# A change to a kernel

A Trainium2 kernel in Tile. Each change is traced through the code before it is run; then its result is given, and at the end why.

## The inputs

From the reference program:

~~~python
kernel_name = 'mk_conv_preact_d2_conv_nchw256_0e73cd'
~~~

The reference program's inputs, by name, type and shape:

~~~text
x: float32 [2, 256, 128, 128]
L0_conv_off_w1: float32 [18, 256, 3, 3]
L0_conv_def_w1: float32 [256, 1, 3, 3]
L0_conv_bw1: float32 [256]
L0_conv_bb1: float32 [256]
L0_conv_off_w2: float32 [18, 256, 3, 3]
L0_conv_def_w2: float32 [256, 1, 3, 3]
L0_conv_bw2: float32 [256]
L0_conv_bb2: float32 [256]
L0_conv_off_w3: float32 [18, 256, 3, 3]
L0_conv_def_w3: float32 [256, 1, 3, 3]
L0_conv_bw3: float32 [256]
L0_conv_bb3: float32 [256]
L0_conv_conv_w: float32 [256, 256, 1, 1]
L0_conv_conv_b: float32 [256]
L0_conv_n1_w: float32 [256]
L0_conv_n1_b: float32 [256]
L0_conv_n2_w: float32 [256]
L0_conv_n2_b: float32 [256]
L0_conv_mlp_w1: float32 [512, 256]
L0_conv_mlp_b1: float32 [512]
L0_conv_mlp_w2: float32 [256, 512]
L0_conv_mlp_b2: float32 [256]
L1_conv_weight: float32 [256, 256, 3, 3]
L1_conv_bias: float32 [256]
L1_conv_Wp: float32 [1]
L1_conv_Wn: float32 [1]
~~~

## The kernel

This version passes the check below. Parts that the changes do not touch are left out, as marked.

~~~python
# ... lines 1 to 3 stand in the diff
from concourse import mybir
from concourse._compat import with_exitstack
from concourse.masks import make_identity
F32 = mybir.dt.float32
I32 = mybir.dt.int32
U32 = mybir.dt.uint32
AF = mybir.ActivationFunctionType
ALU = mybir.AluOpType
AX = mybir.AxisListType
PSUM = bass.MemoryType.PSUM
DRAM = bass.MemoryType.DRAM
P = 128
W = 128
C = 256
KC = C // P
HID = 512
MC = HID // P
R = 4
NG = R * W
DILS = (1, 9, 12)
NTAP = 27
NOFF = 2 * NTAP
NZ = NTAP * 18
ZG = 8
ZRING = 40
LN_EPS = 1e-6
GN_EPS = 1e-5
REACH = 3
LIMIT = float(REACH)
RI, CI = 2, 10
TR, TC = RI + 2 * REACH, CI + 2 * REACH
NT = -(-(W + 2 * REACH) // CI)
WT = NT * CI + 2 * REACH
AO = 9
# ... lines 38 to 44 stand in the diff
THR_HI = 3277.0 / 2.0**16
THR_LO = THR - THR_HI
THR_HALF_ULP = 2.0**-29
@with_exitstack
def conv_preact_kernel(ctx: ExitStack, tc: tile.TileContext, t: dict, out: bass.AP):
    nc = tc.nc
    x = t["x"]
    NB, _, H, _ = x.shape
    HW = H * W
    NGRP = H // R
    NR = (H + 2 * REACH) // RI
    HT = NR * RI + 2 * REACH
    const = ctx.enter_context(tc.tile_pool(name="const", bufs=1))
# ... lines 58 to 61 left out
    mhalf = const.tile([P, NG // 32], F32, name="mhalf")
    nc.vector.memset(mhalf, -0.5)
    mean_w = const.tile([P, P], F32, name="mean_w")
    nc.vector.memset(mean_w, 1.0 / C)
    def load(name, shape, src):
        tl = const.tile(shape, F32, name=name)
        nc.sync.dma_start(tl, src)
        return tl
    gmask = load("gmask", [P, P], t["gmask"])
    convw = load("convw", [P, KC, C], t["convw"].rearrange("(k p) o -> p k o", p=P))
    w1 = load("w1", [P, KC, HID], t["w1"].rearrange("(k p) o -> p k o", p=P))
    w2 = load("w2", [P, MC, C], t["w2"].rearrange("(k p) o -> p k o", p=P))
    defw = load("defw", [P, KC, NTAP], t["defw"].rearrange("(k p) t -> p k t", p=P))
    bw = load("bw", [P, 3, KC], t["bw"])
    bb = load("bb", [P, 3, KC], t["bb"])
    b1 = load("b1", [P, MC], t["b1"])
    b2 = load("b2", [P, KC], t["b2"])
    convb = load("convb", [P, KC], t["convb"])
    n1w = load("n1w", [P, KC], t["n1w"])
    n1b = load("n1b", [P, KC], t["n1b"])
    n2w = load("n2w", [P, KC], t["n2w"])
    n2b = load("n2b", [P, KC], t["n2b"])
    l1b = load("l1b", [P, KC], t["l1b"])
    def dram(name, shape):
        return [scratch.tile(shape, F32, name=f"{name}{b}", tag=f"{name}{b}") for b in range(NB)]
    table = dram("table", [HT * WT, C])
    NPAIR = H // RI + 1
    hats = dram("hats", [NOFF // 6, NPAIR, NH, RI * W])
    offd = dram("offd", [H, W, NOFF])
    g12d = dram("g12d", [C, HW])
    x1d = dram("x1d", [C, HW])
    yd = scratch.tile([3, C, HW], F32, name="yd")
    stats2 = [
        const.tile([P, KC, NGRP, 6], F32, name=f"stats2_{b}", tag=f"stats2_{b}") for b in range(NB)
    ]
    def group_norm(stats, name, psum):
# ... lines 98 to 100 left out
        mean = const.tile([P, KC], F32, name=f"{name}_mean", tag=f"{name}_mean")
        rstd = const.tile([P, KC], F32, name=f"{name}_rstd", tag=f"{name}_rstd")
        pm = psum()
        nc.tensor.matmul(pm[:, 0:KC], lhsT=gmask, rhs=mv[:, :, 0], start=True, stop=True)
        nc.vector.tensor_copy(mean, pm[:, 0:KC])
        d = small.tile([P, KC], F32, name="gnd", tag="gnd")
        nc.vector.tensor_tensor(d, mv[:, :, 0], mean, ALU.subtract)
        nc.vector.tensor_tensor(d, d, d, ALU.mult)
        nc.vector.tensor_tensor(d, d, mv[:, :, 1], ALU.add)
        pv = psum()
        nc.tensor.matmul(pv[:, 0:KC], lhsT=gmask, rhs=d, start=True, stop=True)
        var = small.tile([P, KC], F32, name="gnvar", tag="gnvar")
        nc.vector.tensor_scalar(var, pv[:, 0:KC], GN_EPS, None, ALU.add)
# ... lines 114 to 120 stand in the diff
    amax = const.tile([P, NB * (H // ZG)], F32, name="amax")
    def phase_a(b, pool, psum, k):
        mean, rstd = gn1[b]
        tv = table[b].rearrange("(y x) c -> y x c", x=WT)
        zero = k["zero"]
        for y0, y1 in ((0, 2 * REACH), (2 * REACH + H, HT)):
            for yy in range(y0, y1):
                for x0 in range(0, WT, P):
                    n = min(P, WT - x0)
                    nc.sync.dma_start(tv[yy, x0 : x0 + n, :], zero[0:n])
        for x0, x1 in ((0, 2 * REACH), (2 * REACH + W, WT)):
            for xx in range(x0, x1):
                nc.sync.dma_start(tv[2 * REACH : 2 * REACH + H, xx, :], zero[0:H])
        zr = k["zr"]
        def columns(g):
            xt = pool.tile([P, KC, R, W], F32, name="xa", tag="xa", bufs=3)
            nc.sync.dma_start(
                xt, x[b].rearrange("(k p) h w -> p k h w", p=P)[:, :, g * R : (g + 1) * R, :]
            )
            for c in range(KC):
                normalise(xt[:, c], xt[:, c], mean[:, c : c + 1], rstd[:, c : c + 1])
            ts = pool.tile([P, R, C], F32, name="ts", tag="ts", bufs=2)
            for h in range(R // 2):
                tp = psum.tile([P, 512], F32, name="tpa", tag="tp", bufs=2)
                for j in range(2):
                    for c in range(KC):
                        nc.tensor.transpose(
                            tp[:, (j * KC + c) * P : (j * KC + c + 1) * P],
                            xt[:, c, 2 * h + j, :],
                            ident,
                        )
                nc.scalar.copy(ts[:, 2 * h : 2 * h + 2, :].rearrange("p r c -> p (r c)"), tp)
            nc.sync.dma_start(
                tv[2 * REACH + g * R : 2 * REACH + (g + 1) * R, 2 * REACH : 2 * REACH + W, :]
# ... lines 155 to 157 left out
            for r in range(R):
                pz = psum.tile([P, 512], F32, name="pz", tag="pz", bufs=2)
                for c in range(KC):
                    nc.tensor.matmul(
                        pz[:, 0:NZ],
                        lhsT=xt[:, c, r, :],
# ... lines 164 to 167 left out
                (nc.scalar.copy if r % 2 else nc.vector.tensor_copy)(
                    zr[:, (g * R + r) % ZRING, :], pz[:, 0:NZ]
                )
        def offsets(G):
            po = psum.tile([P, 512], F32, name="po", tag="po", bufs=1)
            pov = po[:, 0 : ZG * NOFF].rearrange("p (r n) -> p r n", n=NOFF)
            todo = []
            for br, dil in enumerate(DILS):
                for tap in (4, 0, 1, 2, 3, 5, 6, 7, 8):
                    ky, kx = tap // 3 - 1, tap % 3 - 1
                    y = max(G * ZG, -ky * dil)
                    y1 = min((G + 1) * ZG, H - ky * dil)
                    while y < y1:
                        s = (y + ky * dil) % ZRING
                        n = min(y1 - y, ZRING - s)
                        todo.append((br, tap, k["dxs"].index(kx * dil), y - G * ZG, s, n))
                        y += n
            for i, (br, tap, dx, r0, s, n) in enumerate(todo):
                z0 = (br * 9 + tap) * 18
                nc.tensor.matmul(
                    pov[:, r0 : r0 + n, br * 18 : br * 18 + 18],
# ... lines 189 to 191 left out
                    stop=i == len(todo) - 1,
# ... lines 193 to 207 left out
        def make_hats(g, offs, r0):
            pp = psum.tile([P, 512], F32, name="pp", tag="pp", bufs=1)
            for r in range(R):
                nc.tensor.transpose(pp[0:NOFF, r * W : (r + 1) * W], offs[:, r0 + r, :], ident)
            pl = k["planes"][g % 2]
            nc.vector.tensor_copy(pl[0:NOFF, :], pp[0:NOFF, :])
            for q in range(NOFF // 6):
                ph = psum.tile([P, 512], F32, name="ph", tag="ph", bufs=2)
                nc.tensor.matmul(
                    ph[0:NH],
                    lhsT=k["hatw"][0:NPLANE, q * NH : (q + 1) * NH],
# ... lines 219 to 222 left out
                hb = pool.tile([P, NG], F32, name="hb", tag="hb", bufs=4)
                nc.scalar.activation(hb[0:NH], ph[0:NH], AF.Abs)
                nc.vector.tensor_scalar(hb[0:NH], hb[0:NH], 1.0, 1.0, ALU.min, ALU.subtract)
                odd = pair_parity(q)
                r = 0
                while r < R:
                    j, i = divmod(g * R + r + odd, RI)
                    n = RI - i if i else (R - r) // RI * RI or R - r
                    if n < RI:
                        nc.sync.dma_start(
                            hats[b][q, j, :, i * W : (i + n) * W],
                            hb[0:NH, r * W : (r + n) * W],
                        )
                    else:
                        nc.sync.dma_start(
                            hats[b][q, j : j + n // RI].rearrange("j h n -> h j n"),
                            hb[0:NH, r * W : (r + n) * W].rearrange(
                                "h (j n) -> h j n", n=RI * W
# ... lines 241 to 244 left out
        for g in range(NGRP):
            columns(g)
            while G < H // ZG and min(H - 1, G * ZG + ZG - 1 + max(DILS)) < (g + 1) * R:
                offs = offsets(G)
                for j in range(ZG // R):
                    make_hats(G * (ZG // R) + j, offs, j * R)
                G += 1
    with ExitStack() as actx:
        psum = actx.enter_context(tc.tile_pool(name="ps_a", bufs=1, space=PSUM))
        def gps():
            return psum.tile([P, 512], F32, name="gnps", tag="tp", bufs=2)
        ap = actx.enter_context(tc.tile_pool(name="apool", bufs=1))
        dxs = sorted({d * s for d in DILS for s in (-1, 0, 1)})
        k = {
            "dxs": dxs,
            "zero": ap.tile([P, C], F32, name="zero"),
            "wz": ap.tile([P, KC, NZ], F32, name="wz"),
            "shift": ap.tile([P, len(dxs), P], F32, name="shift"),
            "hatw": ap.tile([P, NOFF // 6 * NH], F32, name="hatw"),
            "zr": ap.tile([P, ZRING, NZ], F32, name="zr"),
            "planes": [ap.tile([P, NG], F32, name=f"planes{i}") for i in range(2)],
# ... lines 266 to 272 left out
        XT = min(4, NGRP)
        for b in range(NB):
            stats = ap.tile([P, KC, NGRP, 6], F32, name=f"stats1_{b}", tag=f"stats1_{b}")
            for c in range(KC):
                for g0 in range(0, NGRP, XT):
                    xt = ap.tile([P, XT * NG], F32, name="xt", tag="xt", bufs=3)
                    nc.sync.dma_start(
                        xt,
                        x[b, c * P : (c + 1) * P].rearrange("p h w -> p (h w)")[
                            :, g0 * NG : (g0 + XT) * NG
                        ],
                    )
                    for j in range(XT):
                        nc.vector.bn_stats(stats[:, c, g0 + j, :], xt[:, j * NG : (j + 1) * NG])
            gn1.append(group_norm(stats, f"gn1_{b}", gps))
        for b in range(NB):
            phase_a(b, ap, psum, k)
    far = small.tile([P, 1], F32, name="far", tag="far")
    nc.vector.tensor_reduce(far, amax, AX.X, ALU.max)
    farall = small.tile([P, 1], F32, name="farall", tag="farall")
    nc.gpsimd.partition_all_reduce(farall, far, P, bass.bass_isa.ReduceOp.max)
# ... lines 294 to 464 stand in the diff
                    (hy, 0, [[0, TC], [3 * HP, TR]]),
                    (hx, 3 * TR * HP, [[3 * HP, TC], [0, TR]]),
                ):
# ... lines 468 to 505 stand in the diff
                tap = (ky + 1) * 3 + kx + 1
                x0, x1 = max(0, -REACH - kx * dil), min(W, W + REACH - kx * dil)
                u0 = x0 + kx * dil + REACH
                w = defw[:, c, br * 9 + tap : br * 9 + tap + 1]
# ... lines 510 to 580 stand in the diff
        dw = pool.tile([P, NTAP, C], F32, name="dw", tag="dw", bufs=1)
        nc.sync.dma_start(dw, t["defwt"].partition_broadcast(P))
        with tc.For_i(0, H, 1) as y:
            of = pool.tile([P, NOFF], F32, name="of", tag="of", bufs=1)
            nc.sync.dma_start(of, offd[b][bass.ds(y, 1)].rearrange("a w n -> w (a n)"))
            yb = pool.tile([P, NTAP], F32, name="yb", tag="yb", bufs=1)
            nc.sync.dma_start(
                yb, t["ybase"][bass.ds(y, 1)].rearrange("a n -> (a n)").partition_broadcast(P)
            )
            def tmp(name, n=2 * NTAP, dt=F32):
                return pool.tile([P, n], dt, name=name, tag=name, bufs=1)
            pos, ints, fl, gt, om = tmp("pos"), tmp("ints", dt=I32), tmp("fl"), tmp("gt"), tmp("om")
            ov = of.rearrange("p (b c k) -> p c b k", b=3, c=2)
            for c, src in ((0, yb), (1, xbase)):
                nc.vector.tensor_tensor(
                    pos[:, c * NTAP : (c + 1) * NTAP].rearrange("p (b k) -> p b k", k=9),
                    ov[:, c],
                    src.rearrange("p (b k) -> p b k", k=9),
                    ALU.add,
                )
            for c, hi in ((0, H), (1, W)):
# ... lines 602 to 606 left out
            nc.vector.tensor_tensor(fl, fl, gt, ALU.subtract)
            nc.vector.tensor_tensor(pos, pos, fl, ALU.subtract)
            nc.vector.tensor_scalar(om, pos, -1.0, 1.0, ALU.mult, ALU.add)
            wt, at = tmp("wt", 4 * NTAP), tmp("at", 4 * NTAP, U32)
            xi = gt[:, 0:NTAP]
            for dy, wy in ((0, om), (1, pos)):
                for dx, wx in ((0, om), (1, pos)):
                    s = slice((2 * dy + dx) * NTAP, (2 * dy + dx + 1) * NTAP)
                    nc.vector.tensor_tensor(
                        wt[:, s], wy[:, 0:NTAP], wx[:, NTAP : 2 * NTAP], ALU.mult
                    )
                    nc.vector.tensor_scalar(
                        xi, fl[:, NTAP : 2 * NTAP],
                        float((2 * REACH + dy) * WT + 2 * REACH + dx), None, ALU.add,
                    )
                    nc.vector.scalar_tensor_tensor(
                        at[:, s], fl[:, 0:NTAP], float(WT), xi, ALU.mult, ALU.add
                    )
            acc = pool.tile([P, 3, C], F32, name="acc", tag="acc", bufs=1)
            nc.vector.memset(acc, 0.0)
            for tap in range(NTAP):
                s = pool.tile([P, C], F32, name="s", tag="s", bufs=2)
                for j in range(4):
                    G = pool.tile([P, C], F32, name="G", tag="G", bufs=8)
                    i = j * NTAP + tap
                    nc.gpsimd.indirect_dma_start(
                        out=G,
                        out_offset=None,
                        in_=table[b],
                        in_offset=bass.IndirectOffsetOnAxis(ap=at[:, i : i + 1], axis=0),
                    )
                    w = wt[:, i : i + 1]
                    if j == 0:
                        nc.vector.tensor_scalar(s, G, w, None, ALU.mult)
                    else:
                        nc.vector.scalar_tensor_tensor(s, G, w, s, ALU.mult, ALU.add)
                nc.vector.tensor_tensor(s, s, dw[:, tap, :], ALU.mult)
                nc.vector.tensor_tensor(acc[:, tap // 9, :], acc[:, tap // 9, :], s, ALU.add)
# ... lines 645 to 664 stand in the diff
            pool = bctx.enter_context(tc.tile_pool(name="gpool", bufs=1))
            for b in range(NB):
                sample_any(b, pool, psum)
    with cmp.Else():
        with ExitStack() as bctx:
            psum = bctx.enter_context(tc.tile_pool(name="ps_b", bufs=1, space=PSUM))
            pool = bctx.enter_context(tc.tile_pool(name="bpool", bufs=1))
# ... lines 672 to 690 stand in the diff
        scale = []
        for name in ("wp", "wn"):
            s = pool.tile([P, 1], F32, name=name, tag=name, bufs=1)
            nc.sync.dma_start(s, t[name].partition_broadcast(P))
            scale.append(s)
        wp, wn = scale
        nc.vector.tensor_scalar(wn, wn, -1.0, None, ALU.mult)
        def col(name):
            return pool.tile([P, 1], F32, name=name, tag=name, bufs=1)
        own, m, mh, ml, pr, er, z, nc_ = (
            col(f"q_{i}") for i in ("own", "m", "mh", "ml", "pr", "er", "z", "nc")
        )
# ... lines 703 to 705 left out
        nc.gpsimd.partition_all_reduce(m, own, P, bass.bass_isa.ReduceOp.max)
        def ts(dst, a, s1, op0, s2=None, op1=None):
            nc.vector.tensor_scalar(dst, a, s1, s2, op0, *(() if op1 is None else (op1,)))
        ts(mh, m, 4097.0, ALU.mult)
        nc.vector.tensor_tensor(ml, mh, m, ALU.subtract)
        nc.vector.tensor_tensor(mh, mh, ml, ALU.subtract)
        nc.vector.tensor_tensor(ml, m, mh, ALU.subtract)
        ts(pr, m, THR, ALU.mult)
        nc.vector.scalar_tensor_tensor(er, mh, THR_HI, pr, ALU.mult, ALU.subtract)
        nc.vector.scalar_tensor_tensor(er, mh, THR_LO, er, ALU.mult, ALU.add)
        nc.vector.scalar_tensor_tensor(er, ml, THR_HI, er, ALU.mult, ALU.add)
        nc.vector.scalar_tensor_tensor(er, ml, THR_LO, er, ALU.mult, ALU.add)
        nc.vector.scalar_tensor_tensor(er, m, THR_HALF_ULP, er, ALU.mult, ALU.add)
        ts(z, m, 0.0, ALU.is_equal)
        nc.vector.tensor_tensor(pr, pr, z, ALU.add)
        ts(nc_, er, -1.0, ALU.mult)
        for k in range(KC):
            for tap in range(9):
                w = wq[:, k, tap, :]
                up = pool.tile([P, C], F32, name="up", tag="up", bufs=1)
                ts(up, w, pr, ALU.subtract, er, ALU.is_ge)
                dn = pool.tile([P, C], F32, name="dn", tag="dn", bufs=1)
                ts(dn, w, pr, ALU.add, nc_, ALU.is_le)
                ts(up, up, wp, ALU.mult)
                nc.vector.scalar_tensor_tensor(w, dn, wn, up, ALU.mult, ALU.add)
        return wq
    def phase_c(b, pool, psum, cring, wq):
        mean, rstd = group_norm(
            stats2[b], f"gn2_{b}", lambda: psum.tile([P, 512], F32, name="gnps", tag="gn", bufs=2)
        )
        xv = x1d[b].rearrange("(k p) (h w) -> p k h w", p=P, w=W)
        ov = out[b].rearrange("(k p) h w -> p k h w", p=P)
        for g in range(NGRP):
            lo, hi = max(0, g * R - 1), min(H, g * R + R + 1)
            xl = pool.tile([P, KC, R + 2, W], F32, name="xl", tag="xl", bufs=3)
            r0, n = lo - (g * R - 1), hi - lo
            for k in range(KC):
                nc.sync.dma_start(xl[:, k, r0 : r0 + n, :], xv[:, k, lo:hi, :])
            xc = cring[g % len(cring)]
            for k in range(KC):
                normalise(
                    xc[:, k, r0 : r0 + n, 1 : 1 + W],
                    xl[:, k, r0 : r0 + n, :],
                    mean[:, k : k + 1],
                    rstd[:, k : k + 1],
# ... lines 751 to 753 left out
            if g == NGRP - 1:
                nc.vector.memset(xc[:, :, R + 1, :], 0.0)
            for m in range(KC):
                pc = psum.tile([P, 512], F32, name="pc", tag="pc", bufs=4)
                i = 0
                for k in range(KC):
                    for ky in range(3):
                        for kx in range(3):
                            nc.tensor.matmul(
                                pc,
                                lhsT=wq[:, k, ky * 3 + kx, m * P : (m + 1) * P],
                                rhs=xc[:, k, ky : ky + R, kx : kx + W],
# ... lines 766 to 769 left out
                o = pool.tile([P, NG], F32, name="o", tag="o", bufs=3)
                nc.vector.scalar_tensor_tensor(
                    o,
                    pc,
                    l1b[:, m : m + 1],
                    xl[:, m, 1 : 1 + R, :].rearrange("p r w -> p (r w)"),
                    ALU.add,
                    ALU.add,
                )
                nc.sync.dma_start(
                    ov[:, m, g * R : (g + 1) * R, :].rearrange("p r w -> p (r w)"), o
                )
    with ExitStack() as cctx:
        psum = cctx.enter_context(tc.tile_pool(name="ps_c", bufs=1, space=PSUM))
        cp = cctx.enter_context(tc.tile_pool(name="cpool", bufs=1))
        cring = [
            cp.tile([P, KC, R + 2, W + 2], F32, name=f"cring{i}", tag=f"cring{i}")
            for i in range(3)
        ]
        for xc in cring:
            nc.vector.memset(xc[:, :, :, 0:1], 0.0)
            nc.vector.memset(xc[:, :, :, W + 1 : W + 2], 0.0)
        wq = quantise(cp)
        for b in range(NB):
            phase_c(b, cp, psum, cring, wq)
def kernel(**inputs):
    import concourse.bacc as bacc
    import numpy as np
    from concourse.bass_utils import run_bass_kernel_spmd
    a = {k: np.asarray(v) for k, v in inputs.items()}
    x = a["x"]
    H = x.shape[2]
    l0 = {k[len("L0_conv_") :]: v for k, v in a.items() if k.startswith("L0_conv_")}
    def per_channel(v):
        return v.reshape(-1, P).T
    offw = np.stack([l0[f"off_w{i}"].reshape(9, 2, C, 9) for i in (1, 2, 3)])
# ... lines 806 to 817 left out
    for br, dil in enumerate(DILS):
# ... lines 819 to 869 left out
~~~

## The check

Each version is built for the chip and then run in the instruction-level simulator with its race detector on. The run must end, and the outputs must be finite and agree with the reference within bounds. A version can fail by a data race, a semaphore race, a deadlock, NaN or inf, wrong values, a read of memory that it has not written, or a refusal by the build. The simulator fills memory that was never written with NaN and refuses most reads of bytes that still belong to an earlier tile. Tile gives a tile its slot at its first write; tiles of one tag take their slots in the order in which the code first writes them, while other ready work may be reordered; a deadlock over slots is found when the kernel is built. The race detector takes semaphore waits and drains, with what follows from them, as order. Queue order serves between TensorE's matmuls and transposes, except in the row-tile case below; on another engine it does not order a compute instruction's write after an earlier compute instruction's read, whatever the distance. It also counts as data races, when nothing orders them, two engines on one PSUM bank and 32-partition quadrant, reads included; two matmuls from different row tiles of one tiling mode into one bank and quadrant; and two Pool instructions in which different Q7 cores both read or both write the same 16 partitions, the cores being counted from each operand's start partition. A wait on an engine's compute instruction covers its earlier compute instructions. Most reads of SBUF or PSUM bytes last written under another tensor's name are refused, padding included.

## Change 1, to the kernel above

~~~diff
--- before.py
+++ after.py
@@ -1,3 +1,4 @@
+from collections import deque
 from contextlib import ExitStack
 import concourse.bass as bass
 import concourse.tile as tile
@@ -38,7 +39,11 @@
 WA = 2 * 12 + W
 NH = 3 * (TR + TC)
 RINGS = (12, 28, 32)
-PASSES = ((2,), (1, 0))
+BRS = (0, 1, 2)
+VBUFS = 7
+PEAK = 3
+GAP = 2
+LAG = 5
 XCLS = (0, 1, 2, 8, 9)
 NPLANE = NOFF + RI + len(XCLS) + 1
 THR = 13421773.0 / 2.0**28
@@ -114,7 +119,7 @@
         nc.gpsimd.tensor_tensor(rstd, var, mhalf[:, 0:KC], ALU.pow)
         return mean, rstd
     def normalise(dst, src, mean, rstd):
-        nc.vector.tensor_scalar(dst, src, mean, rstd, ALU.subtract, ALU.mult)
+        return nc.vector.tensor_scalar(dst, src, mean, rstd, ALU.subtract, ALU.mult)
     def pair_parity(q):
         return (REACH + (q % 3 - 1) * DILS[q // 3]) % RI
     gn1 = []
@@ -294,171 +299,214 @@
     flag = const.tile([P, 1], I32, name="flag")
     nc.vector.tensor_scalar(flag, farall, LIMIT, None, ALU.is_gt)
     beyond = nc.values_load(flag[0:1, 0:1], min_val=0, max_val=1)
+    def free(ins):
+        return ins
     class Tail:
-        def __init__(self, b, pool, psum):
-            self.b, self.pool, self.psum = b, pool, psum
-            self.sums = {}
-        def normalised(self, v):
-            pool, psum = self.pool, self.psum
-            pm = psum.tile([P, 512], F32, name="lnm", tag="st", bufs=2)
+        def __init__(self, pool, psum, pin):
+            self.pool, self.psum, self.pin = pool, psum, pin
+            self.waiting, self.running = deque(), []
+            self.now = self.last = 0
+            self.read = set()
+        def begin(self, chain, wait):
+            self.waiting.append([self.now + wait, chain, 0, 1])
+        def may(self, item):
+            others = sum(r[2] for r in self.running if r is not item)
+            if self.running and item is not self.running[0]:
+                young = others - self.running[0][2] + item[3]
+                return young <= VBUFS - PEAK and others + item[3] <= VBUFS
+            return others + item[3] <= VBUFS
+        def advance(self):
+            self.now += 1
+            w = self.waiting
+            if w and w[0][0] <= self.now and self.last + GAP <= self.now and self.may(w[0]):
+                self.running.append(w.popleft())
+                self.last = self.now
+            for item in list(self.running):
+                if item[0] <= self.now and self.may(item):
+                    item[2] = item[3]
+                    n = next(item[1], None)
+                    if n is None:
+                        self.running.remove(item)
+                    else:
+                        n, hold = n if isinstance(n, tuple) else (n, item[2])
+                        item[0], item[2], item[3] = self.now + n, min(hold, item[2]), hold
+        def tile(self, name, tag="v", bufs=VBUFS):
+            return self.pool.tile([P, KC, NG], F32, name=name, tag=tag, bufs=bufs)
+        def bank(self, name):
+            return self.psum.tile([P, 512], F32, name=name, tag="tl", bufs=4)
+        def matmul(self, out, pairs):
+            n = len(pairs)
+            for i, (w, v) in enumerate(pairs):
+                self.pin(
+                    nc.tensor.matmul(out, lhsT=w, rhs=v, start=i == 0, stop=i == n - 1)
+                )
+        def normalised(self, dst, src, what=None, hold=1):
+            pool, pin = self.pool, self.pin
+            pm = self.bank("lnm")
+            self.matmul(pm, [(mean_w, src[:, c, :]) for c in range(KC)])
             for c in range(KC):
-                nc.tensor.matmul(
-                    pm, lhsT=mean_w, rhs=v[:, c, :], start=c == 0, stop=c == KC - 1
-                )
-            for c in range(KC):
-                nc.vector.tensor_tensor(v[:, c, :], v[:, c, :], pm, ALU.subtract)
-            sq = pool.tile([P, KC, NG], F32, name="sq", tag="sq", bufs=2)
-            nc.scalar.activation(sq, v, AF.Square)
-            pv = psum.tile([P, 512], F32, name="lnv", tag="st", bufs=2)
-            for c in range(KC):
-                nc.tensor.matmul(
-                    pv, lhsT=mean_w, rhs=sq[:, c, :], start=c == 0, stop=c == KC - 1
-                )
+                pin(nc.vector.tensor_tensor(dst[:, c, :], src[:, c, :], pm, ALU.subtract))
+            self.read.add(what)
+            yield 3
+            sq = self.tile("sq", "sq", 2)
+            pin(nc.scalar.activation(sq, dst, AF.Square))
+            yield 1
+            pv = self.bank("lnv")
+            self.matmul(pv, [(mean_w, sq[:, c, :]) for c in range(KC)])
             rs = pool.tile([P, NG], F32, name="rs", tag="rs", bufs=2)
-            nc.vector.transpose(rs, pv)
+            pin(nc.vector.transpose(rs, pv))
             ve = pool.tile([P, NG // 32], F32, name="ve", tag="ve", bufs=2)
-            nc.vector.tensor_scalar(
-                ve, rs.rearrange("p (n i) -> p n i", i=32)[:, :, 0], LN_EPS, None, ALU.add
+            pin(
+                nc.vector.tensor_scalar(
+                    ve, rs.rearrange("p (n i) -> p n i", i=32)[:, :, 0], LN_EPS, None, ALU.add
+                )
             )
             nc.gpsimd.tensor_tensor(ve, ve, mhalf, ALU.pow)
-            nc.vector.transpose(rs, ve.unsqueeze(2).broadcast_to([P, NG // 32, 32]))
+            yield 2, hold
+            pin(nc.vector.transpose(rs, ve.unsqueeze(2).broadcast_to([P, NG // 32, 32])))
             for c in range(KC):
-                nc.vector.tensor_tensor(v[:, c, :], v[:, c, :], rs, ALU.mult)
-        def branch(self, br, g, y):
-            b, pool = self.b, self.pool
+                pin(nc.vector.tensor_tensor(dst[:, c, :], dst[:, c, :], rs, ALU.mult))
+        def branch(self, b, br, g, y):
+            pin = self.pin
             cols = slice(g * NG, (g + 1) * NG)
-            self.normalised(y)
-            ge = pool.tile([P, KC, NG], F32, name="ge", tag="ge", bufs=2)
+            gv = g12d[b].rearrange("(k p) f -> p k f", p=P)[:, :, cols]
+            v = self.tile(f"v{br}")
+            yield from self.normalised(v, y, (b, br, g), 1 + br)
+            if br != 0:
+                other = self.tile("other")
+                nc.sync.dma_start(other, gv)
+            if br == 2:
+                xn = self.tile("xn")
+                nc.sync.dma_start(
+                    xn, x[b].rearrange("(k p) h w -> p k (h w)", p=P)[:, :, cols]
+                )
+            yield 3
             for c in range(KC):
-                nc.scalar.activation(
-                    ge[:, c, :], y[:, c, :], AF.Gelu,
-                    scale=bw[:, br, c : c + 1], bias=bb[:, br, c : c + 1],
+                pin(
+                    nc.scalar.activation(
+                        v[:, c, :], v[:, c, :], AF.Gelu,
+                        scale=bw[:, br, c : c + 1], bias=bb[:, br, c : c + 1],
+                    )
                 )
             if br == 2:
-                nc.sync.dma_start(g12d[b].rearrange("(k p) f -> p k f", p=P)[:, :, cols], ge)
-            elif br == 0:
-                self.sums[g] = self.mix(g, ge)
-            else:
-                S = self.sums.pop(g)
-                g12 = pool.tile([P, KC, NG], F32, name="g12", tag="g12", bufs=2)
-                nc.sync.dma_start(g12, g12d[b].rearrange("(k p) f -> p k f", p=P)[:, :, cols])
-                nc.vector.tensor_tensor(S, S, ge, ALU.add)
-                nc.vector.tensor_tensor(S, S, g12, ALU.add)
-                self.finish(g, S)
-        def mix(self, g, ge):
-            pool, psum = self.pool, self.psum
-            mean, rstd = gn1[self.b]
-            xn = pool.tile([P, KC, NG], F32, name="xn", tag="xn", bufs=2)
+                mean, rstd = gn1[b]
+                for c in range(KC):
+                    pin(normalise(xn[:, c], xn[:, c], mean[:, c : c + 1], rstd[:, c : c + 1]))
+            yield 1
+            if br == 2:
+                yield 2
+                yield from self.finish(b, g, v, other, xn)
+                return
+            if br == 1:
+                pin(nc.vector.tensor_tensor(v, v, other, ALU.add))
+            nc.sync.dma_start(gv, v)
+        def finish(self, b, g, S, other, xn):
+            pin = self.pin
+            for m in range(KC):
+                pc = self.bank("pc1")
+                self.matmul(
+                    pc, [(convw[:, c, m * P : (m + 1) * P], xn[:, c, :]) for c in range(KC)]
+                )
+                pin(
+                    nc.vector.scalar_tensor_tensor(
+                        S[:, m, :], pc, convb[:, m : m + 1], S[:, m, :], ALU.add, ALU.add
+                    )
+                )
+            pin(nc.vector.tensor_tensor(S, S, other, ALU.add))
+            yield 4, 1
+            yield from self.normalised(S, S)
+            yield 3
+            for c in range(KC):
+                pin(
+                    nc.scalar.activation(
+                        S[:, c, :], S[:, c, :], AF.Identity,
+                        scale=n1w[:, c : c + 1], bias=n1b[:, c : c + 1],
+                    )
+                )
+            yield 1, 3
+            hT = []
+            for m in range(MC):
+                if m % KC == 0:
+                    hT.append(self.tile("hT"))
+                hp = self.bank("hp")
+                self.matmul(hp, [(w1[:, c, m * P : (m + 1) * P], S[:, c, :]) for c in range(KC)])
+                pin(
+                    nc.scalar.activation(
+                        hT[-1][:, m % KC, :], hp, AF.Gelu, bias=b1[:, m : m + 1]
+                    )
+                )
+                yield 1
+            for m in range(KC):
+                h2 = self.bank("h2")
+                self.matmul(
+                    h2,
+                    [
+                        (w2[:, c, m * P : (m + 1) * P], hT[c // KC][:, c % KC, :])
+                        for c in range(MC)
+                    ],
+                )
+                pin(
+                    nc.vector.scalar_tensor_tensor(
+                        S[:, m, :], h2, b2[:, m : m + 1], S[:, m, :], ALU.add, ALU.add
+                    )
+                )
+                yield 1, 3 if m < KC - 1 else 1
+            yield 3, 2
+            xr = self.tile("xr")
             nc.sync.dma_start(
-                xn,
-                x[self.b].rearrange("(k p) h w -> p k (h w)", p=P)[:, :, g * NG : (g + 1) * NG],
+                xr, x[b].rearrange("(k p) h w -> p k (h w)", p=P)[:, :, g * NG : (g + 1) * NG]
             )
+            yield from self.normalised(S, S, hold=2)
             for c in range(KC):
-                normalise(xn[:, c], xn[:, c], mean[:, c : c + 1], rstd[:, c : c + 1])
-            S = pool.tile([P, KC, NG], F32, name="S", tag="S", bufs=4)
-            for m in range(KC):
-                pc = psum.tile([P, 512], F32, name="pc1", tag="mm", bufs=2)
-                for c in range(KC):
-                    nc.tensor.matmul(
-                        pc,
-                        lhsT=convw[:, c, m * P : (m + 1) * P],
-                        rhs=xn[:, c, :],
-                        start=c == 0,
-                        stop=c == KC - 1,
-                    )
-                nc.vector.scalar_tensor_tensor(
-                    S[:, m, :], pc, convb[:, m : m + 1], ge[:, m, :], ALU.add, ALU.add
-                )
-            return S
-        def finish(self, g, S):
-            b, pool, psum = self.b, self.pool, self.psum
-            xr = pool.tile([P, KC, NG], F32, name="xr", tag="xr", bufs=1)
-            nc.sync.dma_start(
-                xr,
-                x[b].rearrange("(k p) h w -> p k (h w)", p=P)[:, :, g * NG : (g + 1) * NG],
-            )
-            self.normalised(S)
+                pin(
+                    nc.scalar.activation(
+                        xr[:, c, :], xr[:, c, :], AF.Identity, bias=n2b[:, c : c + 1]
+                    )
+                )
+            yield 2
             for c in range(KC):
-                nc.scalar.activation(
-                    S[:, c, :], S[:, c, :], AF.Identity,
-                    scale=n1w[:, c : c + 1], bias=n1b[:, c : c + 1],
-                )
-            hT = pool.tile([P, MC, NG], F32, name="hT", tag="hT", bufs=1)
-            for m in range(MC):
-                hp = psum.tile([P, 512], F32, name="hp", tag="mm", bufs=2)
-                for c in range(KC):
-                    nc.tensor.matmul(
-                        hp,
-                        lhsT=w1[:, c, m * P : (m + 1) * P],
-                        rhs=S[:, c, :],
-                        start=c == 0,
-                        stop=c == KC - 1,
-                    )
-                nc.scalar.activation(hT[:, m, :], hp, AF.Gelu, bias=b1[:, m : m + 1])
-            for m in range(KC):
-                h2 = psum.tile([P, 512], F32, name="h2", tag="mm", bufs=2)
-                for c in range(MC):
-                    nc.tensor.matmul(
-                        h2,
-                        lhsT=w2[:, c, m * P : (m + 1) * P],
-                        rhs=hT[:, c, :],
-                        start=c == 0,
-                        stop=c == MC - 1,
-                    )
-                nc.vector.scalar_tensor_tensor(
-                    S[:, m, :], h2, b2[:, m : m + 1], S[:, m, :], ALU.add, ALU.add
-                )
-            self.normalised(S)
-            for c in range(KC):
-                nc.scalar.activation(
-                    xr[:, c, :], xr[:, c, :], AF.Identity, bias=n2b[:, c : c + 1]
-                )
-                nc.vector.scalar_tensor_tensor(
-                    S[:, c, :], S[:, c, :], n2w[:, c : c + 1], xr[:, c, :], ALU.mult, ALU.add
-                )
-                nc.vector.bn_stats(stats2[b][:, c, g, :], S[:, c, :])
+                pin(
+                    nc.vector.scalar_tensor_tensor(
+                        S[:, c, :], S[:, c, :], n2w[:, c : c + 1], xr[:, c, :], ALU.mult, ALU.add
+                    )
+                )
+                pin(nc.vector.bn_stats(stats2[b][:, c, g, :], S[:, c, :]))
             nc.sync.dma_start(
                 x1d[b].rearrange("(k p) f -> p k f", p=P)[:, :, g * NG : (g + 1) * NG], S
             )
-    def sample_near(b, pool, psum, k):
-        tail = Tail(b, pool, psum)
-        th, hh = table[b].tensor, hats[b].tensor
-        t_off, h_off = table[b].offset, hats[b].offset
+    def sample_near(pool, psum, k):
+        pin = tc.keep_in_program_order
+        tail = Tail(pool, psum, pin)
         HP = RI * W
-        units = [(brs, Rt, br) for brs in PASSES for Rt in range(NR) for br in brs]
-        xts, built, begun = {}, {}, {br: set() for br in range(3)}
-        done = dict.fromkeys(range(3), 0)
-        def load_tiles(brs, Rt):
-            parts = []
-            for t0 in range(0, NT, NT // 2):
-                xt = pool.tile([P, NT // 2, C], F32, name="xs", tag="xs", bufs=3)
-                for T in range(NT // 2):
-                    src = bass.AP(
-                        th,
-                        t_off + (Rt * RI * WT + (t0 + T) * CI) * C,
-                        [[C, TC], [WT * C, TR], [1, C]],
-                    )
-                    nc.sync.dma_start(xt[:, T, :], src)
-                parts.append(xt)
-            xts[brs, Rt] = parts
+        units = [(b, Rt, br) for b in range(NB) for Rt in range(NR) for br in BRS]
+        xts, hbs, owners, begun = {}, {}, {}, set()
+        done = {(b, br): 0 for b in range(NB) for br in BRS}
+        def load_tiles(b, Rt):
+            xts[b, Rt] = []
+            for T in range(NT):
+                xt = pool.tile([P, C], F32, name="xs", tag="xs", bufs=20)
+                src = bass.AP(
+                    table[b].tensor,
+                    table[b].offset + (Rt * RI * WT + T * CI) * C,
+                    [[C, TC], [WT * C, TR], [1, C]],
+                )
+                nc.sync.dma_start(xt, src)
+                xts[b, Rt].append(xt)
         def valid(Rt, br, ky):
             s0 = Rt * RI - REACH - ky * DILS[br]
             i0, i1 = max(0, -s0), min(RI, H - s0)
             return (i0, i1) if i0 < i1 else None
-        def build(u):
-            brs, Rt, br = units[u]
-            dil = DILS[br]
-            A = k["A"][u % len(k["A"])]
-            for ky in (-1, 0, 1):
-                v = valid(Rt, br, ky)
-                if v is None:
-                    continue
-                i0, i1 = v
+        def taps(u):
+            return [ky for ky in (-1, 0, 1) if valid(units[u][1], units[u][2], ky)]
+        def load_hats(u):
+            b, Rt, br = units[u]
+            for ky in taps(u):
+                i0, i1 = valid(Rt, br, ky)
                 j, i = divmod(
-                    Rt * RI - REACH - ky * dil + i0 + pair_parity(br * 3 + ky + 1), RI
+                    Rt * RI - REACH - ky * DILS[br] + i0 + pair_parity(br * 3 + ky + 1), RI
                 )
                 assert i == i0
-                base = h_off + ((br * 3 + ky + 1) * NPAIR + j) * NH * HP
+                base = hats[b].offset + ((br * 3 + ky + 1) * NPAIR + j) * NH * HP
                 hy = pool.tile([P, 3, HP], F32, name="hy", tag="hy", bufs=3)
                 hx = pool.tile([P, 3, HP], F32, name="hx", tag="hx", bufs=3)
                 for h, start, dims in (
@@ -468,38 +516,42 @@
                     if i1 - i0 == RI:
                         nc.sync.dma_start(
                             h.rearrange("p t n -> p (t n)"),
-                            bass.AP(hh, base + start, dims + [[1, 3 * HP]]),
+                            bass.AP(hats[b].tensor, base + start, dims + [[1, 3 * HP]]),
                         )
                     else:
                         for tap in range(3):
                             nc.sync.dma_start(
                                 h[:, tap, i0 * W : i1 * W],
                                 bass.AP(
-                                    hh,
+                                    hats[b].tensor,
                                     base + start + tap * HP + i0 * W,
                                     dims + [[1, (i1 - i0) * W]],
                                 ),
                             )
-                Af = A.rearrange("p t i w -> p (t i w)")
-                part = list(Af.ap[0])
-                dst = bass.AP(
-                    Af.tensor,
-                    Af.offset + ((ky + 1) * 3 * RI + i0) * WA + AO + REACH - dil,
-                    [part, [RI * WA + dil, 3], [WA, i1 - i0], [1, W]],
-                )
+                hbs[u, ky] = hy, hx
+        def build(u, ky):
+            b, Rt, br = units[u]
+            dil = DILS[br]
+            i0, i1 = valid(Rt, br, ky)
+            hy, hx = hbs.pop((u, ky))
+            Af = k["A"][u % len(k["A"])].rearrange("p t i w -> p (t i w)")
+            dst = bass.AP(
+                Af.tensor,
+                Af.offset + ((ky + 1) * 3 * RI + i0) * WA + AO + REACH - dil,
+                [list(Af.ap[0]), [RI * WA + dil, 3], [WA, i1 - i0], [1, W]],
+            )
+            pin(
                 nc.vector.tensor_tensor(
                     dst,
                     hy[:, :, i0 * W : i1 * W].rearrange("p t (i w) -> p t i w", w=W),
                     hx[:, :, i0 * W : i1 * W].rearrange("p t (i w) -> p t i w", w=W),
                     ALU.mult,
                 )
-            built[u] = A
-        def accumulate(br, c, ev, Rt, ky):
+            )
+        def accumulate(u, c, ev, ky):
+            b, Rt, br = units[u]
             dil = DILS[br]
-            v = valid(Rt, br, ky)
-            if v is None:
-                return
-            i0, i1 = v
+            i0, i1 = valid(Rt, br, ky)
             ring = k["rings"][br]
             n_ring = RINGS[br]
             for kx in (0, -1, 1):
@@ -510,71 +562,94 @@
                 i = i0
                 while i < i1:
                     y = Rt * RI - REACH - ky * dil + i
-                    new = (c, y) not in begun[br]
+                    new = (b, br, c, y) not in begun
                     j = i + 1
                     while (
                         j < i1
                         and (y + j - i) % n_ring
-                        and ((c, y + j - i) not in begun[br]) == new
+                        and ((b, br, c, y + j - i) not in begun) == new
                     ):
                         j += 1
                     dst = ring[:, c, y % n_ring : y % n_ring + j - i, x0:x1]
                     src = ev[:, tap * RI + i : tap * RI + j, u0 : u0 + x1 - x0]
                     if new:
                         assert kx == 0
-                        nc.vector.tensor_scalar(dst, src, w, None, ALU.mult)
-                        begun[br] |= {(c, y + m) for m in range(j - i)}
+                        for m in range(y, y + j - i):
+                            owner = owners.get((br, m % n_ring // R))
+                            while owner and owner != (b, br, m // R) and owner not in tail.read:
+                                tail.advance()
+                            owners[br, m % n_ring // R] = b, br, m // R
+                        pin(nc.vector.tensor_scalar(dst, src, w, None, ALU.mult))
+                        begun.update((b, br, c, y + m) for m in range(j - i))
                     else:
-                        nc.vector.scalar_tensor_tensor(dst, src, w, dst, ALU.mult, ALU.add)
+                        pin(
+                            nc.vector.scalar_tensor_tensor(
+                                dst, src, w, dst, ALU.mult, ALU.add
+                            )
+                        )
                     i = j
-        load_tiles(*units[0][0:2])
-        build(0)
-        for u, (brs, Rt, br) in enumerate(units):
+        def sample(u, c):
+            b, Rt, br = units[u]
+            kys = taps(u)
+            tail.advance()
             if u + 1 < len(units):
-                if units[u + 1][0:2] not in xts:
-                    load_tiles(*units[u + 1][0:2])
-                build(u + 1)
-            A = built.pop(u).rearrange("p t i w -> p (t i) w")
-            kys = [ky for ky in (-1, 0, 1) if valid(Rt, br, ky)]
-            m0, m1 = ((kys[0] + 1) * 3 * RI, (kys[-1] + 2) * 3 * RI) if kys else (0, 0)
-            n = m1 - m0
-            for c in range(KC if kys else 0):
-                ev = pool.tile([P, 9 * RI, NT * CI], F32, name="ev", tag="ev", bufs=2)
-                for t0 in range(0, NT, 4):
-                    nt = min(4, NT - t0)
-                    pm = psum.tile([P, 4, 256], F32, name="pm", tag="pm", bufs=2)
-                    for j in range(nt):
-                        T = t0 + j
+                todo = taps(u + 1)
+                for ky in todo[:2] if c == 0 else todo[2:]:
+                    build(u + 1, ky)
+            if not kys:
+                tail.advance()
+                return
+            A = k["A"][u % len(k["A"])].rearrange("p t i w -> p (t i) w")
+            m0, m1 = (kys[0] + 1) * 3 * RI, (kys[-1] + 2) * 3 * RI
+            n = (m1 - m0) * CI
+            ev = pool.tile([P, 9 * RI, NT * CI], F32, name="ev", tag="ev", bufs=2)
+            for T in range(0, NT, 2):
+                if T // 2 == NT // 4:
+                    tail.advance()
+                pm = psum.tile([P, 2, 256], F32, name="pm", tag="pm", bufs=4)
+                for j in range(2):
+                    pin(
                         nc.tensor.matmul(
-                            pm[:, j, 0 : n * CI],
-                            lhsT=xts[brs, Rt][T // (NT // 2)][
-                                :, T % (NT // 2), c * P : (c + 1) * P
-                            ],
-                            rhs=A[:, m0:m1, AO + T * CI : AO + (T + 1) * CI],
+                            pm[:, j, 0:n],
+                            lhsT=xts[b, Rt][T + j][:, c * P : (c + 1) * P],
+                            rhs=A[:, m0:m1, AO + (T + j) * CI : AO + (T + j + 1) * CI],
                             start=True,
                             stop=True,
                         )
+                    )
+                pin(
                     nc.scalar.copy(
-                        ev[:, m0:m1, t0 * CI : (t0 + nt) * CI].rearrange(
+                        ev[:, m0:m1, T * CI : (T + 2) * CI].rearrange(
                             "p m (t j) -> p t m j", j=CI
                         ),
-                        pm[:, 0:nt, 0 : n * CI].rearrange("p t (m j) -> p t m j", j=CI),
-                    )
-                for ky in kys:
-                    accumulate(br, c, ev, Rt, ky)
-            if br == brs[-1]:
-                xts.pop((brs, Rt))
-            while done[br] < NGRP and (
+                        pm[:, :, 0:n].rearrange("p t (m j) -> p t m j", j=CI),
+                    )
+                )
+            for ky in kys:
+                accumulate(u, c, ev, ky)
+        load_tiles(*units[0][0:2])
+        load_hats(0)
+        for ky in taps(0):
+            build(0, ky)
+        load_hats(1)
+        for u, (b, Rt, br) in enumerate(units):
+            if br == BRS[0] and u + len(BRS) < len(units):
+                load_tiles(*units[u + len(BRS)][0:2])
+            for c in range(KC):
+                sample(u, c)
+                if c == 0 and u + 2 < len(units):
+                    load_hats(u + 2)
+            while done[b, br] < NGRP and (
                 Rt == NR - 1
-                or (done[br] + 1) * R - 1 < (Rt + 1) * RI - REACH - DILS[br]
+                or (done[b, br] + 1) * R - 1 < (Rt + 1) * RI - REACH - DILS[br]
             ):
-                g = done[br]
+                g = done[b, br]
                 r0 = g * R % RINGS[br]
-                tail.branch(
-                    br, g,
-                    k["rings"][br][:, :, r0 : r0 + R, :].rearrange("p k r w -> p k (r w)"),
-                )
-                done[br] += 1
+                ring = k["rings"][br][:, :, r0 : r0 + R, :].rearrange("p k r w -> p k (r w)")
+                tail.begin(tail.branch(b, br, g, ring), LAG)
+                done[b, br] += 1
+        while tail.waiting or tail.running:
+            tail.advance()
     def sample_any(b, pool, psum):
         xbase = pool.tile([P, NTAP], F32, name="xbase", tag="xbase", bufs=1)
         nc.sync.dma_start(xbase, t["xbase"])
@@ -645,20 +720,21 @@
             for br in range(3):
                 yT = pool.tile([P, KC, P], F32, name="yT", tag="yT", bufs=2)
                 for c in range(KC):
-                    tp = psum.tile([P, 512], F32, name="tpg", tag="st", bufs=2)
+                    tp = psum.tile([P, 512], F32, name="tpg", tag="tl", bufs=4)
                     nc.tensor.transpose(tp[:, 0:P], acc[:, br, c * P : (c + 1) * P], ident)
                     nc.scalar.copy(yT[:, c, :], tp[:, 0:P])
                 nc.sync.dma_start(
                     yd[br].rearrange("(k p) f -> p k f", p=P)[:, :, bass.ds(y * W, W)], yT
                 )
-        tail = Tail(b, pool, psum)
+        tail = Tail(pool, psum, free)
         for g in range(NGRP):
-            for br in (2, 0, 1):
+            for br in BRS:
                 yt = pool.tile([P, KC, NG], F32, name="yt", tag="yt", bufs=2)
                 nc.sync.dma_start(
                     yt, yd[br].rearrange("(k p) f -> p k f", p=P)[:, :, g * NG : (g + 1) * NG]
                 )
-                tail.branch(br, g, yt)
+                for _ in tail.branch(b, br, g, yt):
+                    pass
     with tc.If(beyond > 0) as cmp:
         with ExitStack() as bctx:
             psum = bctx.enter_context(tc.tile_pool(name="ps_g", bufs=1, space=PSUM))
@@ -672,19 +748,12 @@
             k = {
                 "A": [pool.tile([P, 9, RI, WA], F32, name=f"A{i}") for i in range(2)],
             }
-            ring = pool.tile(
-                [P, KC, max(sum(RINGS[br] for br in brs) for brs in PASSES), W], F32, name="ring"
-            )
-            k["rings"] = {}
-            for brs in PASSES:
-                r0 = 0
-                for br in brs:
-                    k["rings"][br] = ring[:, :, r0 : r0 + RINGS[br], :]
-                    r0 += RINGS[br]
+            k["rings"] = [
+                pool.tile([P, KC, n, W], F32, name=f"ring{i}") for i, n in enumerate(RINGS)
+            ]
             for A in k["A"]:
                 nc.vector.memset(A, 0.0)
-            for b in range(NB):
-                sample_near(b, pool, psum, k)
+            sample_near(pool, psum, k)
     def quantise(pool):
         wq = pool.tile([P, KC, 9, C], F32, name="wq", tag="wq", bufs=1)
         nc.sync.dma_start(wq, t["l1w"].rearrange("(k p) t o -> p k t o", p=P))
~~~

### Trace

1. The hunks in order.
- Import of `deque`. `PASSES` goes; `BRS`, `VBUFS=7`, `PEAK=3`, `GAP=2` and `LAG=5` come in.
- `normalise` now returns its instruction.
- `Tail` becomes a set of generators run by `advance()`. Its tags are `v` (7), `sq` (2), `rs` (2), `ve` (2) and PSUM `tl` (4).
- The branch order becomes 0, 1, 2, with `g12d` carrying a running sum.
- `sample_near` covers all batches, with `xs` 20 slots, `hy`/`hx` 3 each, `pm` 4 banks, and owners guarding the rings.
- `sample_any` uses `tl` and exhausts each generator.
- The rings become three tiles of 12, 28 and 32 rows.

2. PSUM. `pm` is `[P, 2, 256]` F32, 2048 B, one bank, times 4; `tl` takes 4. That is 8 of 8. n is at most 18*10 = 180, below 256. The two `start=True` matmuls of a bank write separate columns and neither accumulates later. T runs 0, 2, ..., 12, and NT=14 is even, so every bank half that is read was written. This closes.

3. SBUF of bpool, in bytes:
- A 21888, rings 72*1024 = 73728, `xs` 20480, `hy`+`hx` 18432, `ev` 20160
- `v` 28672, `sq` 8192, `rs` 4096, `ve` 128

These sum to 195776. The printed constants come to about 12.4 KB, plus 1536 per batch for `stats2` at H=128. With NB=2 these come to about 211.2 KB against about 212.8 KB. The small pool is not printed, so this is tight and no overflow is shown.

4. Does a ring row get overwritten before its chain reads it? A new row runs `while owner and owner != ... and owner not in tail.read: tail.advance()`. The `read.add(what)` stands after the mean matmuls and both subtractions. For br=2, group g is complete before row 4g+32 is begun, so the loop ends. This closes.

5. Banks of `tl`: each is written and read with no `yield` between. `sq` is held over `yield 1`. `rs` is held over `yield 2, hold`, from `transpose(rs, pv)` to the final `mult`. The resume after that yield needs `may(item)` with the raised hold: 1 for br 0, 2 for br 1, 3 for br 2. Can chains refused there keep both `rs` slots while another chain must write a third?

6. Ages at which a br 2 chain acts:
- 0 mean, 3 `sq`, 4 `rs`, 6 asks for 3, 9 Gelu, 12 conv (hold then 1)
- 16 mean, 19 `sq`, 20 `rs`, 22 multiply, 25 Identity, 26 asks for 3, 31 back to 1
- 35 asks for 2, 39 `rs`, 41 multiply, 43 end

A br 1 chain asks for 2 at age 6 and ends at age 10. Each unit makes 4 advances (two per `sample`, empty units included), so one Rt is 12.

7. A middle trip: one br 2 chain starts every 24 ticks and lasts 43. Its request for 3 at age 6 meets an oldest chain holding 3, total 6, and young 3. `young <= VBUFS - PEAK` is 4, so it passes. The `rs` windows do not crowd. This closes for the steady state.

8. The end of a batch, H=128 (`zero[0:H]` allows at most 128), NR=67. Let T be the tick after the br 1 unit of Rt=66. At Rt=65 the bounds are 120 for br 1 and 117 for br 2, so groups 30, 31 of br 1 and 29, 30, 31 of br 2 are left. The first two are queued at T with due time T+5, the last three at T+4 with due time T+9. Still running are X=(2,27), started T-27, and Y=(2,28), started T-3.

9. The following ticks:
- T+3: Y takes 3; it falls to 1 at T+9.
- T+5: C=(1,30) starts. D=(1,31) is refused while Y has 3 (3+1+1=5) and starts at T+10.
- T+11: C takes 2 (1+1+2=4) and ends at T+15. E=(2,29) is refused until then (1+2+1+1=5) and starts at T+16, the tick in which X ends. Y becomes `running[0]`.
- T+16: D takes 2.
- T+18: F=(2,30) starts, young 2+1+1=4.
- T+20: G=(2,31) is refused at the check (2+1+1+1=5); D ends this tick. G starts at T+21.

10. Slots of `rs`: Y writes one at T+17 and frees it at T+19. E writes at T+20. At T+22 E asks for 3: young = F 1 + G 1 + 3 = 5 > 4, refused with `rs` held. F writes the second `rs` at T+22 and is refused at T+24 by the same sum. G's own hold is 1, young 1+1+1=3, so it goes on: `sq` at T+24 and `transpose(rs, pv)` at T+25. E and F resume only after Y ends, at T+40.

11. Can E's release run ahead of G's write? E's last reads of its `rs` are the two `pin(nc.vector.tensor_tensor(dst..., rs, ALU.mult))`, traced some 15 ticks after G's pinned transpose on the same engine. `pin = tc.keep_in_program_order`, by its name, holds VectorE to that order. Tile gives G's `rs` a slot at its first write, which needs E's or F's tile released. Both releases lie behind that write. This is a cycle, and `ve` with 2 slots has the same shape.

12. Could the schedule be off by a tick? Had G started at T+22 or later, E would pass with 1+3=4. The starts of D, E and G rest on `may` being tested before the item loop within a tick, which the printed `advance` shows. An extra advance from the owner loop is not seen: those groups are already read. The tick counts hold for any H a multiple of 4 with enough groups.

13. Remaining places. `g12d`: D writes its sum at T+20 and G reads it at T+27, in program order. `xs`: 14 new tiles against 20 slots wait only on tiles whose matmuls are traced earlier, or on unpinned loads. `sample_any` runs one chain at a time, so nothing piles up.

14. Weighing: the budget counts only `v` slots, while refused chains also hold `rs` and `ve`. The three-group burst of br 2 makes a third holder. This comes on every schedule while the build lays out slots, before any simulation. The forecast is a slot deadlock found at the build. The tight space total is the lesser risk, as is the exact meaning of the ordering call.

Verdict before the run: it deadlocks (chance of passing: 19 in 100).

### Result

The version deadlocked.

~~~text
DeadlockException: Deadlock detected!
Tile hy_45307 (needed by I-45309, InstDMACopy from kernel.py::517) is waiting for a slot of tag 'hy' (without tag= or offset=, a tile's tag is its name) of pool 'bpool' (bufs=3); all of that tag's slots are held by hy_45195, hy_45199, hy_45203.
Tile hx_45308 (needed by I-45310, InstDMACopy from kernel.py::517) is waiting for a slot of tag 'hx' (without tag= or offset=, a tile's tag is its name) of pool 'bpool' (bufs=3); all of that tag's slots are held by hx_45196, hx_45200, hx_45204.
Tile rs_45261 (needed by I-45262, InstStreamTranspose from kernel.py::357) is waiting for a slot of tag 'rs' (without tag= or offset=, a tile's tag is its name) of pool 'bpool' (bufs=2); all of that tag's slots are held by rs_45113, rs_45168.
Tile xs_45375 (needed by I-45376, InstDMACopy from kernel.py::493) is waiting for a slot of tag 'xs' (without tag= or offset=, a tile's tag is its name) of pool 'bpool' (bufs=20); all of that tag's slots are held by xs_44997, xs_44999, xs_45001, xs_45003, xs_45005, xs_45007, xs_45009, xs_45011, xs_45013, xs_45015, xs_45017, xs_45019, xs_45021, xs_45023, xs_45363, xs_45365, xs_45367, xs_45369, xs_45371, xs_45373.
Tile other_45657 (needed by I-45658, InstDMACopy from kernel.py::377) is waiting for a slot of tag 'v' of pool 'bpool' (bufs=7); all of that tag's slots are held by other_45650, v2_44510, v2_44972, v2_45048, v2_45142, xn_45652, xr_45452.
If the tiles on a line above must be live at the same time, raise bufs= for their tag or give some of them another tag.
  line 935, in kernel: with tile.TileContext(nc) as tc:
~~~

## Why change 1 failed

Another version passed the same check. Against the failing version (the hunks that bear on the fault; 2 others are left out):

~~~diff
--- before.py
+++ after.py
@@ -305,7 +305,7 @@
         def __init__(self, pool, psum, pin):
             self.pool, self.psum, self.pin = pool, psum, pin
             self.waiting, self.running = deque(), []
-            self.now = self.last = 0
+            self.now = self.last = self.norms = 0
             self.read = set()
         def begin(self, chain, wait):
             self.waiting.append([self.now + wait, chain, 0, 1])
@@ -340,7 +340,7 @@
                 self.pin(
                     nc.tensor.matmul(out, lhsT=w, rhs=v, start=i == 0, stop=i == n - 1)
                 )
-        def normalised(self, dst, src, what=None, hold=1):
+        def normalised(self, dst, src, what=None):
             pool, pin = self.pool, self.pin
             pm = self.bank("lnm")
             self.matmul(pm, [(mean_w, src[:, c, :]) for c in range(KC)])
@@ -348,6 +348,9 @@
                 pin(nc.vector.tensor_tensor(dst[:, c, :], src[:, c, :], pm, ALU.subtract))
             self.read.add(what)
             yield 3
+            while self.norms == 2:
+                yield 1
+            self.norms += 1
             sq = self.tile("sq", "sq", 2)
             pin(nc.scalar.activation(sq, dst, AF.Square))
             yield 1
@@ -362,25 +365,18 @@
                 )
             )
             nc.gpsimd.tensor_tensor(ve, ve, mhalf, ALU.pow)
-            yield 2, hold
+            yield 2
             pin(nc.vector.transpose(rs, ve.unsqueeze(2).broadcast_to([P, NG // 32, 32])))
             for c in range(KC):
                 pin(nc.vector.tensor_tensor(dst[:, c, :], dst[:, c, :], rs, ALU.mult))
+            self.norms -= 1
         def branch(self, b, br, g, y):
             pin = self.pin
             cols = slice(g * NG, (g + 1) * NG)
             gv = g12d[b].rearrange("(k p) f -> p k f", p=P)[:, :, cols]
             v = self.tile(f"v{br}")
-            yield from self.normalised(v, y, (b, br, g), 1 + br)
-            if br != 0:
-                other = self.tile("other")
-                nc.sync.dma_start(other, gv)
-            if br == 2:
-                xn = self.tile("xn")
-                nc.sync.dma_start(
-                    xn, x[b].rearrange("(k p) h w -> p k (h w)", p=P)[:, :, cols]
-                )
-            yield 3
+            yield from self.normalised(v, y, (b, br, g))
+            yield 3, 1 + br
             for c in range(KC):
                 pin(
                     nc.scalar.activation(
~~~

`normalised` writes `rs` and `ve`, then does `yield 2, hold`. For branch 2 that asks for three `v` slots while two-slot `rs` and `ve` tiles are held, and `may` counts only `v` tiles. At a batch's end three branch 2 chains follow an older one. The first two are refused (1+1+3=5 > `VBUFS - PEAK`=4) with both `rs` slots held. The third, asking for one, runs on to `transpose(rs, pv)`. The refused chains' last reads of `rs` are traced later on VectorE, and `pin` keeps that order, so the slot's release stands behind the write that needs it.

The message shows `rs_45261` waiting on `rs_45113` and `rs_45168`, with four `v2` tiles alive. The `hy`, `hx` and `xs` waits are likely pinned work stuck behind; the `other_45657` wait is likely the second refused chain, traced after the stuck write.

The repair cures it. `while self.norms == 2: yield 1` admits at most two chains between `sq` and the last multiply, matching the two slots of `sq`, `rs` and `ve`. The larger hold moves to `yield 3, 1 + br`, after `self.norms -= 1`. The deciding rule comes from the code (program order through `pin`) and the message (slots).

On a chip. The build stops while the instructions are being ordered, so no program exists and nothing reaches a chip.

The trace in hindsight. The forecast was right. Steps 8 to 11 decided it; their ticks recount, down to E's request at T+22 (1+1+3=5) and the third `rs` write at T+25. The message's two holders and four `v2` tiles match them. Step 8 is false in one detail: the chain (1,29), started at T-7, also runs until T+3, but it ends in that tick before Y asks for 3, so no later sum changes.

Step 13 is false in "G reads it at T+27". G's own request for three is refused there too (E 1 + F 1 + 3 = 5), and again at T+40, when E and F resume, so its read is traced later still. The `g12d` order stands. Step 13 is also false on `xs`: `load_tiles` for the next Rt runs before the current Rt's matmuls are traced, so 8 of its 14 tiles wait on tiles whose matmuls come later. This closes no cycle of its own, because those loads are not pinned; the message's `xs` line, with 14 older and 6 newer holders, shows that state.

Step 3 left space open. The printed hunks of the passing version change no pool size, so that total most likely fits. Step 11 rested on the name of `tc.keep_in_program_order`; the result bears that out. Step 11's remark on `ve` was not named by the message.

To carry over. When interleaved chains are admitted by a budget for one pool tag and traced in pinned order, check every other tag held across a yield where a chain can be refused. Count the holders in the burst at a batch's end, not only in the steady state.
